# A change to a kernel

A Trainium2 kernel in raw Bass. Each change is traced through the code before it is run; then its result is given, and at the end why.

## The inputs

The reference program's inputs, by name, type and shape:

~~~text
x: float32 [16, 56, 256]
ctx_2048: float32 [16, 1500, 256]
L0_attn_w_qkv: float32 [768, 256]
L0_attn_w_out: float32 [256, 256]
L0_attn_w_c1: float32 [64, 256]
L0_attn_w_c2: float32 [1, 64]
L0_xattn_wq: float32 [256, 256]
L0_xattn_bq: float32 [256]
L0_xattn_wkv: float32 [512, 256]
L0_xattn_bkv: float32 [512]
L0_xattn_wp: float32 [256, 256]
L0_xattn_bp: float32 [256]
L0_ffn_gate_w: float32 [256, 8]
L0_ffn_gate_b: float32 [8]
L0_ffn_w1: float32 [8, 256, 1024]
L0_ffn_b1: float32 [8, 1024]
L0_ffn_w2: float32 [8, 1024, 256]
L0_ffn_b2: float32 [8, 256]
~~~

## The kernel

This version passes the check below. Parts that the changes do not touch are left out, as marked.

~~~python
from contextlib import ExitStack
import math
import numpy as np
import concourse.bass as bass
from concourse import mybir
ALU = mybir.AluOpType
ACT = mybir.ActivationFunctionType
AX = mybir.AxisListType
F32 = mybir.dt.float32
F32R = mybir.dt.float32r
BF16 = mybir.dt.bfloat16
F16 = mybir.dt.float16
U32 = mybir.dt.uint32
I32 = mybir.dt.int32
B, S, D = 16, 56, 256
M = 1500
H, DH = 16, 16
E, F = 8, 1024
P = 128
CH = D // P
SP = 64
TILES = B * SP // P
# ... lines 23 to 29 stand in the diff
CHUNKS, MC = 3, 500
MT = 125
TPC = MC // MT
UNITS = 4 * CHUNKS
FT = F // P
A_STEPS = 15
GT = 2 * B * S // P + E - 1
REGION = B * S // P
XT = E * REGION + GT - 2 * B * S // P
DUMP = XT * P
ROUTE = 14
EARLY = 5
# ... lines 42 to 48 stand in the diff
BANK_O = 5
BANK_KV = 6
XG_BANK, H_BANK = 0, 1
Y_BANKS = (6, 5)
BANK_A = 7
W_BANKS = ((BANK_S + 1, BANK_S + 2), (BANK_T, BANK_T + 1))
def decoder_layer(nc, x_tok, x_T, ctx_T, w_qkv_T, w_out_T, wq, bq_row, w_kv_T, bk_col, bv_row, wp, bp_row,
                  gate_w, gate_b_row, w1, b1, w2, b2, rope_cos, rope_sin, head_mask, pair_mask, causal, ident, iota_row, sel,
                  before, valid, dump, iota_tiles, out):
    with ExitStack() as ctx:
        def sb(name, shape, dt=F32):
            return ctx.enter_context(nc.sbuf_tensor(name, shape, dt))[:]
        def sem(name):
            return ctx.enter_context(nc.semaphore(name))
        ps = ctx.enter_context(nc.psum_tensor("ps", [P, 8, 512], F32))
        id32 = sb("id32", [P, P])
# ... lines 65 to 124 left out
        def sb(name, shape, dt=F32):
            return attention.enter_context(nc.sbuf_tensor(name, shape, dt))[:]
# ... lines 127 to 143 left out
        wkv_lo = sb("wkv_lo", [P, CH, 2 * D], F32R)
        ctx_raw = sb("ctx_raw", [P, 2, CH, MC])
        ctx_hi = sb("ctx_hi", [P, 2, CH, MC], F32R)
        ctx_lo = sb("ctx_lo", [P, 2, CH, MC], F32R)
        k_st = sb("k_st", [KA, 2, PAIRS, M + 4], F16)
        k_two = sb("k_two", [P, CH + 1, 2, MC], F16)
        q_st = sb("q_st", [KS, PAIRS, P], F16)
        v_sb = sb("v_sb", [P, 2, M // MT, H, VW])
        cos_sb = sb("cos_sb", [P, DH])
        sin_sb = sb("sin_sb", [P, 2, DH // 2])
        hmask = sb("hmask", [P, HG])
        causal_sb = sb("causal_sb", [P, SP])
        sel_sb = sb("sel_sb", [P, 32])
        bv_b = sb("bv_b", [P, D])
        bk_sb = sb("bk_sb", [P, CH])
# ... lines 159 to 165 stand in the diff
        a_pT = a_kbd[:, 0].rearrange("p c h s -> p (c h s)").rearrange("p (r n) -> p r n", r=PAIRS)
        qbd = sb("qbd", [KA, 2, PAIRS, 2, S], F16)
        pmask = sb("pmask", [KS, 2])
        a_q3 = a_s[:].rearrange("p h s -> p (h s)")[:, 0:PAIRS * KS].rearrange("p (r i d) -> p r i d", r=PAIRS, i=3)
        a_xq = sb("a_xq", [P, D], BF16)
        a_mx = sb("a_mx", [P, H])
        a_rs = sb("a_rs", [P, H])
        a_sum = sb("a_sum", [P, H])
        a_st = sb("a_st", [P, 6])
        a_mv = sb("a_mv", [P, 2])
        a_ve = sb("a_ve", [P, 1])
        a_pace = sb("a_pace", [P, 1])
        a_rstd = sb("a_rstd", [P, 1])
# ... lines 179 to 185 stand in the diff
        b_s = sb("b_s", [P, 1])
        b_rs = sb("b_rs", [P, 1])
        b_st = sb("b_st", [P, 6])
        b_mv = sb("b_mv", [P, 2])
        b_ve = sb("b_ve", [P, 1])
        b_rstd = sb("b_rstd", [P, 1])
        b_pace = sb("b_pace", [P, 1])
        b_y = sb("b_y", [P, D])
        b_x2 = sb("b_x2", [P, D])
        b_q, b_oq = a_q1, a_xq
        b_x2T = a_t2[:, 0:D].rearrange("p (c n) -> p c n", c=CH)
        b_oqT = a_t2[:, D:D + P].bitcast(BF16).rearrange("p (c n) -> p c n", c=CH)
        staging = pT[:].rearrange("p a m n -> p (a m n)")
        wkv_raw = staging[:, 0:CH * 2 * D].rearrange("p (c n) -> p c n", c=CH)
        spare = v_sb[:, 1].rearrange("p m h d -> p (m h d)")
# ... lines 201 to 209 left out
        sb = whole
# ... lines 211 to 230 left out
        small_in = sem("small_in")
        w_nat_in = sem("w_nat_in")
        x_in = sem("x_in")
        ctx_in = [sem(f"ctx_in{k}") for k in range(2)]
        out_done = sem("out_done")
        set_dve = sem("set_dve")
        set_pe = sem("set_pe")
        set_act = sem("set_act")
        set_pool = sem("set_pool")
        ctx_hi_done = sem("ctx_hi_done")
        ctx_lo_done = sem("ctx_lo_done")
        unit_done = sem("unit_done")
        k_hi_done = sem("k_hi_done")
        unit_out = sem("unit_out")
        s_done = sem("s_done")
# ... lines 246 to 253 stand in the diff
        exp_done = sem("exp_done")
        pv_done = sem("pv_done")
        rsum_done = sem("rsum_done")
        o_read = sem("o_read")
        ones_in = sem("ones_in")
        ones_v = sem("ones_v")
        oT_done = sem("oT_done")
        o_back_done = sem("o_back_done")
        o_done = sem("o_done")
        k_out = [sem(f"k_out{g}") for g in range(CH)]
        k_in = [sem(f"k_in{i}") for i in range(CH + 1)]
        qbd_done = sem("qbd_done")
        a_qk_done = sem("a_qk_done")
        a_rope_mul = sem("a_rope_mul")
        a_rope = sem("a_rope")
# ... lines 269 to 367 left out
        k_dram = nc.dram_tensor("k_dram", (CH + 1, P, 2, MC), F16).ap()
# ... lines 369 to 385 left out
        def home(k, t):
            return BANK_S if t == 0 and k in (2, 4, 6) else BANK_A
# ... lines 388 to 391 left out
        def key_turn(b, c, g):
            n = CHUNKS * b + c
# ... lines 394 to 405 left out
        A_AT_DVE = {s: k for s, k in A_AT.items() if k not in (5, 6, 8)} | {7: 5}
# ... lines 407 to 409 left out
        def _(dve):
# ... lines 411 to 414 left out
            V.tensor_tensor(wkv_lo[:], wkv_raw, wkv_hi[:].bitcast(F32), ALU.subtract).then_inc(set_dve, 1)
            def weights_grid(n):
                a, shape = W_GRID[n], [P, CH, D]
                am, s, rs = w_am[:, :, n], w_s[:, :, n], w_rs[:, :, n]
                V.tensor_reduce(am, w_nat[n], AX.X, ALU.max, apply_absolute_value=True).then_inc(set_dve, 1)
# ... lines 420 to 425 left out
            def weights_int8(n):
# ... lines 427 to 430 left out
                V.tensor_scalar(w_int[n], w_t[n], ROUND + 127.0, ROUND, ALU.min, ALU.subtract).then_inc(set_dve, 1)
                for c in range(CH):
                    V.tensor_scalar(w_diag[n][:, c], id32[:], w_s[:, c, n:n + 1], None, ALU.mult).then_inc(set_dve, 1)
            def ctx_hi_step(b, j, c, first=False):
                k = (CHUNKS * j + c) % 2
                dve.wait_ge(ctx_in[k], 8 * (CHUNKS * b + c - k) + 16)
                if not first:
                    dve.wait_ge(unit_done, UNITS * b + C_FREE[c])
                V.tensor_copy(ctx_hi[:, k], ctx_raw[:, k]).then_inc(ctx_hi_done, 1)
            def unit_step(b, par, u):
                c, g = UNIT[u]
                if g in KEYS:
                    i = key_place(par, c, g)
                    dve.wait_ge(unit_done, UNITS * b + u + 1)
                    dve.wait_ge(k_hi_done, len(KEY_UNITS) * b + KEY_UNITS.index(u) + 1)
                    V.scalar_tensor_tensor(k_two[:, i, 1], ps[:, BANK_KV, 0:MC], bk_sb[:, g:g + 1], k_two[:, i, 0],
                                           ALU.add, ALU.subtract).then_inc(unit_out, 1)
# ... lines 448 to 454 stand in the diff
                    dve.wait_ge(s_part, CHUNKS * (p - 1) + c + 1)
# ... lines 456 to 470 stand in the diff
                V.reciprocal(rsum[:].unsqueeze(2), o[:, :, DH:VW]).then_inc(rsum_done, 1)
                dve.wait_ge(rsum_done, t + 1)
                V.tensor_tensor(o_all[:, t].rearrange("p (h d) -> p h d", h=H), o[:, :, 0:DH],
                                rsum[:].unsqueeze(2).to_broadcast([P, H, DH]), ALU.mult).then_inc(o_read, 1)
                dve.wait_ge(o_read, t + 1)
                V.tensor_tensor(o_all[:, t], o_all[:, t], bv_b[:], ALU.add).then_inc(o_done, 1)
            def a_step(k, t):
                if k == 0:
                    dve.wait_ge(a_qk_done, t + 1)
                    qk = ps[:, BANK_A].rearrange("p (h d) -> p h d", d=DH)
                    V.tensor_tensor(a_t1.rearrange("p (h d) -> p h d", d=DH), qk,
                                    cos_sb[:].unsqueeze(1).to_broadcast([P, 2 * H, DH]), ALU.mult).then_inc(a_rope_mul, 1)
                    qk2 = ps[:, BANK_A].rearrange("p (h i e) -> p h i e", i=DH // 2, e=2)
                    t2 = a_t2.rearrange("p (h i e) -> p h i e", i=DH // 2, e=2)
                    for e in range(2):
# ... lines 486 to 494 left out
                elif k == 5:
                    dve.wait_ge(a_exp_done, t + 1)
                    V.tensor_reduce(a_sum[:], a_p.rearrange("p (h s) -> p h s", h=H), AX.X, ALU.add).then_inc(a_sum_done, 1)
# ... lines 498 to 502 left out
                elif k == 9:
# ... lines 504 to 515 left out
                    V.tensor_scalar(a_x1, a_y, a_mv[:, 0:1], a_rstd[:], ALU.subtract, ALU.mult).then_inc(a_x1_done, 1)
                elif k == 10:
                    dve.wait_ge(a_x1_done, t + 1)
                    V.tensor_reduce(a_am[:], a_x1, AX.X, ALU.max, apply_absolute_value=True).then_inc(a_quant, 1)
# ... lines 520 to 528 left out
                    V.tensor_scalar(a_xq[:], a_q1, ROUND, None, ALU.subtract).then_inc(a_xq_done, 1)
# ... lines 530 to 536 left out
                elif k in (13, 14):
                    h = k - 13
                    dve.wait_ge(a_qhi_done, 2 * t + h + 1)
                    low = q_st[2 * PD:KS, 4 * h:4 * h + 4]
                    V.tensor_tensor(low, ps[2 * PD:KS, BANK_A].rearrange("p (r n) -> p r n", r=4), low,
                                    ALU.subtract).then_inc(a_qlo_done, 1)
            def a_tail(k, t):
                if k == 4:
                    dve.wait_ge(a_masked, 2 * t + 2)
                    V.tensor_reduce(a_mx[:], a_s, AX.X, ALU.max).then_inc(a_max_done, 1)
                    dve.wait_ge(a_max_done, t + 1)
                    V.tensor_tensor(a_s, a_s, a_mx[:].unsqueeze(2).to_broadcast([P, H, SP]), ALU.subtract).then_inc(a_sub_done, 1)
            def first_shift(half):
                hs = slice(HG * half, HG * half + HG)
                dve.wait_ge(a_masked, half + 1)
                V.tensor_reduce(a_mx[:, hs], a_s[:, hs], AX.X, ALU.max).then_inc((h0_max, a_max_done)[half], 1)
                dve.wait_ge((h0_max, a_max_done)[half], 1)
                V.tensor_tensor(a_s[:, hs], a_s[:, hs], a_mx[:, hs].unsqueeze(2).to_broadcast([P, HG, SP]),
                                ALU.subtract).then_inc((h0_sub, a_sub_done)[half], 1)
            def first_division(half):
# ... lines 557 to 559 left out
                V.tensor_reduce(a_sum[:, hs], p, AX.X, ALU.add).then_inc((h0_sum, a_sum_done)[half], 1)
# ... lines 561 to 570 left out
            def b_step(k, t):
# ... lines 572 to 579 left out
                elif k == 6:
# ... lines 581 to 588 left out
                    V.tensor_tensor(r_gap[:], r_top[:, 1:2], r_top[:, 0:1], ALU.subtract).then_inc(route, 1)
# ... lines 590 to 597 left out
                elif k == 7:
# ... lines 599 to 605 left out
                    V.tensor_reduce(r_slot[:], r_prod[:], AX.X, ALU.add).then_inc(route, 1)
# ... lines 607 to 612 left out
            def b_tail(k, t):
                if k == 0:
                    dve.wait_ge(o_done, t + 1)
                    o = o_all[:, bass.ds(t, 1)].rearrange("p a n -> p (a n)")
                    V.tensor_reduce(b_am[:], o, AX.X, ALU.max, apply_absolute_value=True).then_inc(b_grid, 1)
# ... lines 618 to 623 left out
                elif k == 1:
                    dve.wait_ge(b_grid, 5 * t + 4)
                    V.tensor_scalar(b_q, b_q, ROUND - 127.0, ROUND + 127.0, ALU.max, ALU.min).then_inc(b_grid, 1)
                    dve.wait_ge(b_grid, 5 * t + 5)
                    V.tensor_scalar(b_oq[:], b_q, ROUND, None, ALU.subtract).then_inc(b_oq_done, 1)
                elif k == 2:
                    dve.wait_ge(b_sum, 3 * t + 1)
                    V.tensor_tensor(b_y, b_y, bp_b[:], ALU.add).then_inc(b_sum, 1)
                    dve.wait_ge(b_sum, 3 * t + 2)
                    V.tensor_tensor(b_y, b_y, x1_all[:, bass.ds(t, 1)].rearrange("p a n -> p (a n)"), ALU.add).then_inc(b_sum, 1)
                    dve.wait_ge(b_sum, 3 * t + 3)
                    V.bn_stats(b_st[:], b_y).then_inc(b_ln, 1)
                    dve.wait_ge(b_ln, 3 * t + 1)
                    V.memset(b_pace[:], 0.0)
                    V.bn_aggr(b_mv[:], b_st[:]).then_inc(b_ln, 1)
                    dve.wait_ge(b_ln, 3 * t + 2)
                    V.tensor_scalar(b_ve[:], b_mv[:, 1:2], EPS, None, ALU.add).then_inc(b_ln, 1)
                elif k == 3:
# ... lines 642 to 648 stand in the diff
                V.tensor_scalar(p_back[:, 2:3], p_back[:, 0:1], -1.0, float((TILES + 1) * P - 1), ALU.mult, ALU.add).then_inc(tail_set, 1)
                dve.wait_ge(tail_set, 3)
                V.tensor_scalar(rows_all[:, :, D], iota_t[:, 0:TILES], float(P), p_back[:, 1:2], ALU.mult, ALU.add).then_inc(tail_set, 1)
                V.tensor_copy(rows_all[:, :, D + 3], zeros[:, 0:TILES]).then_inc(tail_set, 1)
            n = [0]
            def own(ins):
                ins.then_inc(p_dve, 1)
                n[0] += 1
            def settle():
                dve.wait_ge(p_dve, n[0])
            def ends_of(counts):
                src = counts
                for i, step in enumerate((1, 2, 4)):
                    own(V.tensor_tensor(scan_e[:, i % 2, 4:], scan_e[:, src, 4:], scan_e[:, src, 4 - step:4 + E - step], ALU.add))
                    settle()
                    src = i % 2
                return scan_e[:, src, 4:]
            def early_counts():
# ... lines 667 to 669 left out
                own(V.tensor_scalar(scan_e[:, 2, 4:], n_full[:], ROUND, ROUND, ALU.add, ALU.subtract))
# ... lines 671 to 673 left out
            def early_table():
# ... lines 675 to 679 left out
                own(V.tensor_reduce(e_sum[:, few], e_cmp[:, few], AX.X, ALU.add))
# ... lines 681 to 683 left out
                own(V.tensor_reduce(t_done[:, few], e_done[:, few], AX.X, ALU.add))
                own(V.scalar_tensor_tensor(t_row[:, few], e_sum[:, few], float(REGION), iota_t[:, few], ALU.mult, ALU.add))
                settle()
                own(V.tensor_tensor(r_tab[:, few], t_row[:, few], t_done[:, few], ALU.subtract))
                at["early tiles known"] = n[0]
                own(V.tensor_tensor(shift[:], scan_e[:, 0, 4:], n_full[:], ALU.subtract))
# ... lines 690 to 693 left out
            def late_table():
# ... lines 695 to 699 left out
                own(V.tensor_scalar(n_late[:], n_late[:], ROUND, ROUND, ALU.add, ALU.subtract))
                settle()
                own(V.tensor_tensor(scan_e[:, 2, 4:], n_late[:], taken[:, 0:E], ALU.subtract))
                own(V.tensor_tensor(shift[:], taken[:, 1:E + 1], taken[:, 0:E], ALU.subtract))
                settle()
                own(V.tensor_tensor(n_late[:], shift[:], scan_e[:, 2, 4:], ALU.subtract))
# ... lines 706 to 709 left out
                own(V.tensor_reduce(e_sum[:, late], e_cmp[:], AX.X, ALU.add))
# ... lines 711 to 713 left out
                own(V.tensor_reduce(t_done[:, late], e_done[:], AX.X, ALU.add))
                own(V.scalar_tensor_tensor(t_row[:, late], e_sum[:, late], float(REGION), iota_t[:, few], ALU.mult, ALU.add))
                settle()
                own(V.scalar_tensor_tensor(r_tab[:, late], t_row[:, late], taken[:, 0:1], t_done[:, late], ALU.add, ALU.add))
                at["late tiles known"] = n[0]
            def batch(b, j, t, t_next, units_on, t_before):
                for slot in range(1, PAIRS + 1):
                    at_slot = PAIRS * j + slot
                    ak = A_AT_DVE.get(at_slot, -1)
                    bk = (B_SLOTS if t_next is not None else B_SLOTS_LAST).get(at_slot, -1)
                    bt = (B_TAILS if t_next is not None else B_TAILS_LAST).get(at_slot, -1)
                    bt_behind = (B_TAILS_BEHIND if t_next is not None else B_TAILS_BEHIND_LAST).get(at_slot, -1)
                    if slot < PAIRS or units_on:
                        b_of, p_of = (b, slot) if slot < PAIRS else (b + 1, 0)
                        if units_on:
# ... lines 729 to 740 stand in the diff
                    elif slot == 2 and j == 0:
                        o_step(t - 1)
                    if t_before is not None:
                        b_step(bk, t_before)
                        b_tail(bt, t_before)
                    if units_on:
                        for u in unit_slots(slot):
                            unit_step(b + 1, 1 - j, u)
                    if t_before is not None:
                        b_tail(bt_behind, t_before)
                    if slot == 1 and units_on:
                        ctx_hi_step(b + 1, 1 - j, 1)
                    elif slot == 3 and units_on:
                        ctx_hi_step(b + 1, 1 - j, 2)
                    elif slot == 7 and t_next is not None:
                        ctx_hi_step(b + 2, j, 0)
                    if t_next is not None:
                        a_tail(ak, t_next)
# ... lines 759 to 764 left out
            V.tensor_tensor(ctx_lo[:, 0], ctx_raw[:, 0], ctx_hi[:, 0].bitcast(F32), ALU.subtract).then_inc(ctx_lo_done, 1)
# ... lines 766 to 768 left out
            a_step(0, 0)
            dve.wait_ge(w_nat_in, 32)
            weights_grid(0)
            kbd_part(0)
            weights_int8(0)
            unit_step(0, 0, 2)
            a_step(3, 0)
            first_shift(0)
            a_step(4, 0)
            first_shift(1)
            first_division(0)
            first_division(1)
            ctx_hi_step(0, 0, 2)
            weights_grid(1)
            a_step(9, 0)
            unit_step(0, 0, 5)
# ... lines 785 to 791 stand in the diff
            dve.wait_ge(set_dve, W_SCALED)
            unit_step(0, 0, 6)
            a_step(12, 0)
            weights_int8(1)
            a_step(13, 0)
            unit_step(0, 0, 8)
# ... lines 798 to 804 stand in the diff
                batch(2 * it, 0, it, it + 1, True, it - 1)
                batch(2 * it + 1, 1, it, it + 1, True, it - 1)
            batch(B - 2, 0, TILES - 1, None, True, TILES - 2)
            batch(B - 1, 1, TILES - 1, None, False, TILES - 2)
            def xgT_step(g):
                dve.wait_ge(tx_done, g + 1)
                if g < 2:
                    dve.wait_ge(st_done, CHUNKS * PAIRS * (B - 1))
                V.tensor_copy(xgT[:, g % 2], ps[:, XG_BANK, 0:D].rearrange("p (c n) -> p c n", c=CH)).then_inc(xgT_done, 1)
            def gate(g):
                row, q = xg[:, g % 2], g % 4
                one = slice(q, q + 1)
                if g == EARLY:
                    dve.wait_ge(p_dve, at["late tiles known"])
                if g > EARLY:
                    dve.wait_ge(added, 16 * (g - 3))
# ... lines 821 to 872 left out
            def w2_lo_step(g):
                e = dve.value_load(e_tab[0:1, g:g + 1], min_val=0, max_val=E - 1)
                dve.wait_ge(w2_hi_done, g - EARLY + 1)
                V.tensor_tensor(w2_lo[:, g % 2], w2_sb[:, bass.ds(e, 1)].rearrange("p a f n -> p (a f) n"),
                                w2_hi[:, g % 2].bitcast(F32), ALU.subtract).then_inc(w2_lo_done, 1)
            def h_lo_step(g, fs=slice(0, FT), half=0):
                dve.wait_ge(h_hi_done, g - EARLY + 1 + half)
                V.tensor_tensor(h_lo[:, g % 2, fs], hT[:, g % 2, fs], h_hi[:, g % 2, fs].bitcast(F32),
                                ALU.subtract).then_inc(h_lo_done, 1)
# ... lines 882 to 885 left out
            def y_parts(k):
# ... lines 887 to 890 left out
                V.tensor_tensor(y_lo[:, k], y_sb[:, g % 2], y_hi[:, k].bitcast(F32), ALU.subtract).then_inc(y_lo_done, 1)
# ... lines 892 to 910 left out
            def normalise(q):
                dve.wait_ge(f_rstd, q + 1)
                for t in (2 * q, 2 * q + 1):
                    V.tensor_scalar(o_all[:, t], last_sum(t), mv8[:, t, 0:1], sm[:, 5, t:t + 1],
                                    ALU.subtract, ALU.mult).then_inc(f_out[q], 1)
# ... lines 916 to 931 left out
        def _(sp):
# ... lines 933 to 939 left out
            def load_ctx(b, j, c, first=False):
                if not first:
                    sp.wait_ge(ctx_lo_done, CHUNKS * b + c - 1)
                sp.dma_start(ctx_raw[:, (CHUNKS * j + c) % 2], ctx_T[bass.ds(b, 1), c].rearrange("a p c n -> (a p) c n")).then_inc(ctx_in[(CHUNKS * j + c) % 2], 16)
            def keys(b, par, u):
                c, g = UNIT[u]
                i = key_place(par, c, g)
                sp.wait_ge(unit_out, UNITS * b + u + 1)
                sp.dma_start(k_dram[i], k_two[:, i]).then_inc(k_out[g], 16)
                sp.wait_ge(k_out[g], 16 * (CHUNKS * b + c + 1))
                for r, part in enumerate((0, 1, 0)):
                    sp.dma_start(k_st[PD * r:PD * r + PD, par, 4 * g:4 * g + 4, MC * c:MC * c + MC],
                                 k_dram[i, :, part].rearrange("(r d) n -> d r n", r=4)).then_inc(k_in[i], 16)
            load_ctx(0, 0, 0, True)
            load_x(0, True)
            for dst, src in FOR_DEC:
                sp.dma_start(dst, src[:]).then_inc(dec_in, 16)
            for n, src in enumerate((wq, wp)):
                sp.dma_start(w_nat[n], src[:]).then_inc(w_nat_in, 16)
            load_ctx(0, 0, 1, True)
            for dst, src in SMALL:
# ... lines 961 to 967 stand in the diff
            load_ctx(1, 1, 0)
            keys(0, 0, 2)
            keys(0, 0, 5)
            keys(0, 0, 6)
            load_ctx(1, 1, 1)
            load_x(1)
            keys(0, 0, 8)
            load_ctx(1, 1, 2)
            keys(0, 0, 11)
            def clear(rows, done, it, q):
                sp.dma_start(rows[bass.ds(it, 1), :, 2 * q:2 * q + 2].rearrange("a p e n -> (a p) e n"),
                             zeros[:].unsqueeze(1).to_broadcast([P, 2, XW])).then_inc(done, 16)
            def keep_x2(t, kept):
                sp.wait_ge(b_x2_kept, kept)
                sp.dma_start(sums_tiles[bass.ds(t, 1)].rearrange("a p n -> (a p) n"),
# ... lines 983 to 1008 left out
            sp.wait_ge(ctx_lo_done, CHUNKS * B)
# ... lines 1010 to 1023 left out
            sp.wait_ge(st_done, CHUNKS * PAIRS * (B - 1))
# ... lines 1025 to 1048 left out
            for q in range(TILES // 2):
                two = slice(2 * q, 2 * q + 2)
                sp.wait_ge(f_out[q], 2)
                for j in range(2):
                    sp.dma_start(out_rows[j, :, two], o_all[SP * j:SP * j + S, two]).then_inc(out_done, 16)
            sp.wait_ge(out_done, 16 * TILES)
        @block.gpsimd
        def _(pool):
            nc.gpsimd.memset(ones[:], 1.0).then_inc(set_pool, 1)
            nc.gpsimd.memset(neg_half[:], -0.5).then_inc(set_pool, 1)
            nc.gpsimd.memset(a_vb[:], 0.0).then_inc(set_pool, 1)
            nc.gpsimd.memset(ones16[:], 1.0).then_inc(set_pool, 1)
            nc.gpsimd.memset(zeros[:], 0.0).then_inc(set_pool, 1)
            nc.gpsimd.memset(ohsum[:], 0.0).then_inc(set_pool, 1)
            nc.gpsimd.memset(euler[:], math.e).then_inc(set_pool, 1)
            nc.gpsimd.memset(taken[:, E:E + 1], 0.0).then_inc(set_pool, 1)
            nc.gpsimd.memset(scan_e[:, :, 0:4], 0.0).then_inc(set_pool, 1)
# ... lines 1066 to 1075 stand in the diff
                    pool.wait_ge(unit_done, UNITS * b + C_FREE[c])
                k = (CHUNKS * j + c) % 2
                pool.wait_ge(ctx_hi_done, CHUNKS * b + c + 1)
                for half in range(2):
                    for c2 in range(CH):
                        a = slice(MC // 2 * half, MC // 2 * half + MC // 2)
                        last = nc.gpsimd.tensor_tensor(ctx_lo[:, k, c2, a], ctx_raw[:, k, c2, a], ctx_hi[:, k, c2, a].bitcast(F32),
                                                       ALU.subtract)
                last.then_inc(ctx_lo_done, 1)
            def kbd_step(t, batches=(0, 1)):
                pool.wait_ge(a_qkT_done, t + 1)
                for g in range(CH):
                    for j in batches:
                        nc.gpsimd.tensor_tensor(
                            a_kbd[:, j, g],
# ... lines 1091 to 1098 left out
            def qbd_step(t, j, h, first=False):
                if j == 0:
                    pool.wait_ge(a_qlo_done, 2 * t + h + 1)
                if not first and h == 0:
                    pool.wait_ge(st_done, CHUNKS * PAIRS * (2 * t + j - 1))
                nc.gpsimd.tensor_tensor(
                    qbd[0:KS, j, 4 * h:4 * h + 4],
                    q_st[:, 4 * h:4 * h + 4, SP * j:SP * j + S].unsqueeze(2).to_broadcast([KS, 4, 2, S]),
                    pmask[:].unsqueeze(1).unsqueeze(3).to_broadcast([KS, 4, 2, S]), ALU.mult).then_inc(qbd_done, 1)
            ctx_lo_step(0, 0, 1, True)
            pool.wait_ge(dec_in, 16 * len(FOR_DEC))
            nc.gpsimd.tensor_copy(id16[:], id32[:]).then_inc(set_pool, 1)
            nc.gpsimd.tensor_copy(id_f16[:], id32[:, 0:QW]).then_inc(set_pool, 1)
            kbd_step(0, (1,))
            pool.wait_ge(small_in, 16 * len(SMALL))
            nc.gpsimd.tensor_copy(before16[:], before32).then_inc(set_pool, 1)
# ... lines 1115 to 1123 left out
            def iteration(it, t_before):
# ... lines 1125 to 1132 left out
                if t_before is not None:
# ... lines 1134 to 1187 left out
        def _(act):
# ... lines 1189 to 1195 left out
            def k_hi_step(b, u):
# ... lines 1197 to 1201 left out
                nc.scalar.activation(k_two[:, i, 0], ps[:, BANK_KV, 0:MC], ACT.Identity,
                                     bias=bk_sb[:, g:g + 1]).then_inc(k_hi_done, 1)
            def v_step(b, par, u):
                c, g = UNIT[u]
                m = TPC * c + 2 * (g - 2)
# ... lines 1207 to 1215 left out
            def row_step(b, par, p):
                act.wait_ge(row_done, PAIRS * b + p + 1)
                copy(qbd[KS:KA, par, p].rearrange("p h s -> p (h s)"),
                     ps[KS:KA, BANK_T + CHUNKS * p % 2, TPC * QW:TPC * QW + S].bitcast(F16)).then_inc(row_out, 1)
            def exp_step(b, p, g):
                n = CHUNKS * p + g
                act.wait_ge(st_done, CHUNKS * PAIRS * b + n + 1)
                nc.scalar.activation(pT[0:MT, (PAIRS * b + p) % 3, TPC * g:TPC * g + TPC],
                                     ps[0:MT, BANK_T + n % 2, 0:TPC * QW].rearrange("p (t n) -> p t n", t=TPC),
                                     ACT.Exp).then_inc(exp_done, 1)
            def oT_step(b, half):
                act.wait_ge(pv_done, PAIRS * b + 4 * half + 4)
                copy(oT_sb[:, b % 2, 4 * half:4 * half + 4], ps[:, BANK_O, 0:4 * QW].rearrange("p (c n) -> p c n", c=4)).then_inc(oT_done, 1)
            def a_step(k, t):
                if k == 1:
                    act.wait_ge(a_v_done, t + 1)
                    for j in range(2):
                        for hp in range(2):
                            src = ps[SP * j:SP * j + SP, BANK_A, 0:D].rearrange("p (r h d) -> p r h d", r=PAIRS, h=2)
                            copy(a_vb[SP * hp:SP * hp + SP, :, j, DH * hp:DH * hp + DH], src[:, :, hp]).then_inc(a_vb_done, 1)
                elif k == 2:
                    act.wait_ge(a_tqk_done, t + 1)
                    copy(a_qkT, ps[:, home(k, t)].rearrange("p (c n) -> p c n", c=4)).then_inc(a_qkT_done, 1)
                elif k == 4:
                    act.wait_ge(a_sub_done, t + 1)
                    nc.scalar.activation(a_p, a_p, ACT.Exp).then_inc(a_exp_done, 1)
                elif k in (5, 6):
                    act.wait_ge(a_tp_done, 2 * t + k - 4)
                    copy(a_pT[:, 4 * (k - 5):4 * (k - 5) + 4], ps[:, home(k, t)].rearrange("p (c n) -> p c n", c=4)).then_inc(a_pT_done, 1)
                elif k == 8:
                    act.wait_ge(a_to_done, t + 1)
                    copy(a_oT, ps[:, BANK_A, 0:D].rearrange("p (c n) -> p c n", c=CH)).then_inc(a_oT_done, 1)
                elif k == 9:
                    act.wait_ge(a_x1_done, t + 1)
                    copy(x1_all[:, bass.ds(t, 1)].rearrange("p a n -> p (a n)"), a_x1).then_inc(a_x1_kept, 1)
                elif k == 11:
                    act.wait_ge(a_txq_done, t + 1)
                    copy(a_xqT[:], ps[:, BANK_A].bitcast(BF16)[:, 0:D].rearrange("p (c n) -> p c n", c=CH)).then_inc(a_xqT_done, 1)
                elif k in (13, 14):
                    h = k - 13
                    act.wait_ge(a_tq_done, 2 * t + h + 1)
                    copy(q_st[:, 4 * h:4 * h + 4], ps[0:KS, BANK_A].rearrange("p (r n) -> p r n", r=4)).then_inc(a_qhi_done, 1)
# ... lines 1258 to 1270 left out
            def batch(b, j, t_next, units_on, t_before):
                for slot in range(1, PAIRS + 1):
                    p, even = slot - 1, slot % 2 == 0
                    us = unit_slots(slot) if units_on else []
                    row_step(b, j, p)
# ... lines 1276 to 1283 left out
                    if t_next is not None:
                        a_step(A_AT_ACT.get(PAIRS * j + slot, -1), t_next)
# ... lines 1286 to 1293 left out
                    if t_before is not None:
                        b_step((B_SLOTS if t_next is not None else B_SLOTS_LAST).get(PAIRS * j + slot, -1), t_before)
                    if even:
                        units(b + 1, 1 - j, us[1:])
            act.wait_ge(set_pool, 2)
# ... lines 1299 to 1301 left out
            for k in range(A_STEPS):
# ... lines 1303 to 1308 left out
                elif k == 9:
                    units(0, 0, us[:1])
                    a_step(k, 0)
                    units(0, 0, us[1:])
                else:
                    a_step(k, 0)
# ... lines 1315 to 1368 left out
                if g == GT - 1:
                    h_hi_step(g, slice(4, FT), 1)
                elif g >= EARLY:
                    h_hi_step(g)
            for q in (0, 2):
                act.wait_ge(f_mean, q // 2 + 1)
                act.wait_ge(f_rstd, q + 1)
                for t in (2 * q, 2 * q + 1):
                    nc.scalar.activation(o_all[:, t], last_sum(t), ACT.Identity, bias=sm[:, 6, t:t + 1]).then_inc(f_centre, 1)
                for t in (2 * q, 2 * q + 1):
                    act.wait_ge(f_centre, t + 1 - q)
                    nc.scalar.activation(o_all[:, t], o_all[:, t], ACT.Copy, scale=sm[:, 5, t:t + 1]).then_inc(f_out[q], 1)
        @block.tensor
        def _(pe):
            mm = nc.tensor.matmul
# ... lines 1384 to 1390 stand in the diff
                for g in range(CH):
                    for c in range(CH):
                        last = transpose(ps[:, W_BANKS[n][0]].bitcast(BF16)[:, c * D + g * P:c * D + g * P + P],
                                         w_int[n][:, g, c * P:c * P + P], P)
                last.then_inc(set_pe, 1)
                pe.wait_ge(set_dve, W_INT[n] + 4)
                if n == 1:
                    pe.wait_ge(b1_in, 16)
                    transpose(ps[:, W_BANKS[1][1], D:D + E * FT], b1_nat[:], E * FT)
                mm(ps[:, W_BANKS[n][1], 0:D], ones[:], w_diag[n].rearrange("p c n -> p (c n)"), start=True, stop=True).then_inc(set_pe, 1)
            SPLIT = ((0, 0), (0, 1), (1, 0))
            def unit(b, j, u, first=False):
                c, g = UNIT[u]
                place = (CHUNKS * j + c) % 2
                cs, ws = (ctx_hi, ctx_lo), (wkv_hi, wkv_lo)
                pe.wait_ge(ctx_lo_done, CHUNKS * b + c + 1)
                if not first:
                    pe.wait_ge(unit_out, UNITS * b + u)
                if g < 2:
                    for i, (x, w) in enumerate(SPLIT):
                        for k in range(CH):
                            last = mm(ps[:, BANK_KV, 0:MC], ws[w][:, k, P * g:P * g + P], cs[x][:, place, k, :],
# ... lines 1413 to 1421 left out
            def scores(b, j, p, first=False):
                if p == 0:
                    for i in (0, 2):
                        pe.wait_ge(k_in[i], 48 * ((CHUNKS * (b + 1) + 1 - i // 2) // 2))
                elif p == 4:
                    pe.wait_ge(k_in[1], 48 * CHUNKS * (b + 1))
                if p % 4 == 0:
                    pe.wait_ge(qbd_done, 2 * b + p // 4 + 1)
                if not first:
                    pe.wait_ge(max_done, PAIRS * b + p)
                for c in range(CHUNKS):
                    last = mm(ps[0:QW, BANK_S + c, 0:MC], qbd[0:KS, j, p].rearrange("p h s -> p (h s)"),
                              k_st[0:KS, j, p, MC * c:MC * c + MC], start=True, stop=True)
                last.then_inc(s_done, 1)
            def scores_by_bank(b, j, p):
                if p == 4:
                    pe.wait_ge(k_in[1], 48 * CHUNKS * (b + 1))
                    pe.wait_ge(qbd_done, 2 * b + 2)
                for c in range(CHUNKS):
                    if p == 1:
                        pe.wait_ge(max_done, PAIRS * b + 1)
                    else:
                        pe.wait_ge(max_part, CHUNKS * (p - 2) + c + 1)
# ... lines 1445 to 1454 stand in the diff
                if g == 0:
                    pe.wait_ge(row_out, PAIRS * b + p + 1)
                if isinstance(b, int) and b == 0 and n == 0:
                    pe.wait_ge(ones_in, 16)
                if not (isinstance(b, int) and b == 0 and n < 2):
                    pe.wait_ge(exp_done, CHUNKS * PAIRS * b + n - 1)
                for i in range(TPC):
                    a = MC * g + MT * i
                    last = mm(ps[:, BANK_T + n % 2, QW * i:QW * i + QW], k_st[:, j, p, a:a + P],
                              qbd[:, j, p].rearrange("p h s -> p (h s)"), start=True, stop=True)
                last.then_inc(st_done, 1)
            def pv(b, j, p):
                if p == 0:
                    pe.wait_ge(unit_out, UNITS * (b + 1))
                    if j == 1:
# ... lines 1470 to 1476 left out
                pe.wait_ge(exp_done, CHUNKS * (PAIRS * b + p + 1))
                for hp in range(2):
                    for m in range(M // MT):
                        i = m % TPC
                        last = mm(ps[32 * i:32 * i + VW, BANK_O, QW * (p % 4) + S * hp:QW * (p % 4) + S * hp + S],
                                  v_sb[0:MT, j, m, 2 * p + hp], pT[0:MT, (PAIRS * b + p) % 3, m, S * hp:S * hp + S],
                                  start=(m < TPC), stop=(m >= M // MT - TPC))
                last.then_inc(pv_done, 1)
            def o_back(t):
                pe.wait_ge(oT_done, 4 * t + 4)
                for h in range(H):
                    for j in range(2):
                        last = mm(ps[SP * j:SP * j + S, BANK_O, VW * h:VW * h + VW], oT_sb[:, j, h // 2, S * (h % 2):S * (h % 2) + S],
                                  sel_sb[:, 0:VW], start=True, stop=True)
                last.then_inc(o_back_done, 1)
            def a_step(k, t, first=False):
# ... lines 1493 to 1558 left out
                elif k in (13, 14):
# ... lines 1560 to 1564 left out
                    for r in range(4):
                        last = transpose(A[0:KS, P * r:P * r + P], a_q3[:, 4 * h + r].rearrange("p i d -> p (i d)"), P)
# ... lines 1567 to 1612 left out
            def batch(b, j, t_next, units_on, t_before):
                for slot in range(1, PAIRS + 1):
                    p, even = slot - 1, slot % 2 == 0
                    us = unit_slots(slot) if units_on else []
                    bk = (B_SLOTS if t_next is not None else B_SLOTS_LAST).get(PAIRS * j + slot, -1)
# ... lines 1618 to 1629 left out
                    if t_next is not None:
                        if t_before is not None:
                            b_over(2 if PAIRS * j + slot == 8 else B_SLOTS.get(PAIRS * j + slot - 1, -1), t_before)
                        a_step(A_AT.get(PAIRS * j + slot, -1), t_next)
# ... lines 1634 to 1637 left out
                    if even:
                        if t_before is not None:
                            b_step(bk, t_before, t_next is not None)
                        for u in us[1:]:
                            unit(b + 1, 1 - j, u)
                    else:
                        for u in us:
                            unit(b + 1, 1 - j, u)
                        for q in (p - 2, p - 1):
                            if q >= 0:
                                pv(b, j, q)
                            elif b > 0:
                                pv(b - 1, 1 - j, PAIRS + q)
                        if t_before is not None:
                            b_step(bk, t_before, t_next is not None)
                        if t_next is None and PAIRS * j + slot == 11:
                            mm(ps[:, BANK_KV, 0:E], ones16[:], oh16[:], start=True, stop=False)
# ... lines 1655 to 1661 stand in the diff
            unit(0, 0, 0, True)
            pe.wait_ge(dec_in, 16 * len(FOR_DEC))
            for k in range(A_STEPS):
                a_step(k, 0, True)
                if k == 5:
                    weights_step(0)
                for u in FIRST_UNITS.get(k, ()):
                    unit(0, 0, u)
            weights_step(1)
            unit(0, 0, 9)
            pe.wait_ge(set_act, 2)
            scores(0, 0, 0, True)
            unit(0, 0, 10)
            pe.wait_ge(set_act, 4)
            pe.wait_ge(b1_out, 1)
# ... lines 1677 to 1685 left out
            def tx(g):
                if g == 0:
                    pe.wait_ge(max_done, PAIRS * B)
# ... lines 1689 to 1800 left out
def dump_rows():
    row, tile, choice = np.ogrid[0:P, 0:TILES, 0:2]
    return np.where(row % SP < S, 0, DUMP + (choice * TILES + tile) * P + row).astype(np.float32)
def tables():
# ... lines 1805 to 1811 left out
    pair = (np.arange(KS)[:, None] % PD // DH == np.arange(2)[None, :]).astype(np.float32)
    causal = np.where(np.arange(SP)[None, :] <= (np.arange(P) % SP)[:, None], 0.0, MASKED).astype(np.float32)
    return {"rope_cos": cos, "rope_sin": np.ascontiguousarray(sin_pair), "head_mask": head, "pair_mask": pair, "causal": causal,
            "ident": np.eye(P, dtype=np.float32), "sel": np.tile(np.eye(32, dtype=np.float32), (P // 32, 1)),
            "before": np.triu(np.ones((P, P), np.float32), 1),
            "valid": (np.arange(P) % SP < S).astype(np.float32).reshape(P, 1), "dump": dump_rows(),
            "iota_tiles": np.ascontiguousarray(np.broadcast_to(np.arange(GT, dtype=np.float32), (P, GT))),
            "iota_row": np.ascontiguousarray(np.broadcast_to(np.arange(E, dtype=np.float32), (P, E)))}
def kernel(x, ctx_2048, L0_attn_w_qkv, L0_attn_w_out, L0_attn_w_c1, L0_attn_w_c2, L0_xattn_wq, L0_xattn_bq,
# ... lines 1821 to 1829 left out
    xp[:, :S] = np.asarray(x)
    xp = xp.reshape(TILES, P, D)
    ct = np.asarray(ctx_2048).reshape(B, CHUNKS, MC, CH, P).transpose(0, 1, 4, 3, 2)
# ... lines 1833 to 1848 left out
    out = nc.dram_tensor("out", (B, S, D), F32, kind="ExternalOutput").ap()
# ... lines 1850 to 1852 left out
~~~

## The check

Each version is built for the chip and then run in the instruction-level simulator with its race detector on. The run must end, and the outputs must be finite and agree with the reference within bounds. A version can fail by a data race, a semaphore race, a deadlock, NaN or inf, wrong values, a read of memory that it has not written, or a refusal by the build. The simulator fills memory that was never written with NaN and refuses most reads of bytes that still belong to an earlier tile.

## Change 1, to the kernel above

~~~diff
--- before.py
+++ after.py
@@ -23,7 +23,7 @@
 HG = P // DH
 PD = 2 * DH
 KS = 3 * PD
-KA = KS + 2
+KA = KS + 1
 PAIRS = H // 2
 QW = 2 * S
 VW = DH + 1
@@ -42,7 +42,6 @@
 XW = D + 4
 EPS = 1e-5
 ROUND = 12582912.0
-SHIFT = 4096.0
 MASKED = -1e30
 BANK_S = 0
 BANK_T = 3
@@ -159,7 +158,7 @@
         pT = sb("pT", [P, 3, M // MT, QW])
         oT_sb = sb("oT_sb", [P, 2, PAIRS, QW])
         id_f16 = sb("id_f16", [P, QW], F16)
-        nm_row = sb("nm_row", [P, KA], F16)
+        nm_row = sb("nm_row", [P, KS + 2], F16)
         a_t2 = sb("a_t2", [P, 2 * D])
         a_p = a_s[:].rearrange("p h s -> p (h s)")
         a_q1 = sb("a_q1", [P, D])
@@ -179,7 +178,7 @@
         a_am = sb("a_am", [P, 1])
         a_sx = sb("a_sx", [P, 1])
         a_rsx = sb("a_rsx", [P, 1])
-        negmax = sb("negmax", [P, 1])
+        sb("beside_part", [P, 1])
         neg_part = sb("neg_part", [P, CHUNKS])
         rsum = sb("rsum", [P, H])
         b_am = sb("b_am", [P, 1])
@@ -246,8 +245,6 @@
         max_done = sem("max_done")
         s_part = sem("s_part")
         max_part = sem("max_part")
-        nm_hi_done = sem("nm_hi_done")
-        nm_lo_done = sem("nm_lo_done")
         row_done = sem("row_done")
         row_out = sem("row_out")
         st_done = sem("st_done")
@@ -448,7 +445,7 @@
             def max_step(b, p):
                 n = PAIRS * b + p + 1
                 dve.wait_ge(s_done, n)
-                V.tensor_reduce(negmax[0:QW], ps[0:QW, BANK_S:BANK_S + CHUNKS, 0:MC], AX.XY, ALU.max,
+                V.tensor_reduce(nm_row[0:QW, KS:KA], ps[0:QW, BANK_S:BANK_S + CHUNKS, 0:MC], AX.XY, ALU.max,
                                 negate=True).then_inc(max_done, 1)
             def max_by_bank(b, p):
                 for c in range(CHUNKS):
@@ -456,15 +453,8 @@
                     V.tensor_reduce(neg_part[0:QW, c:c + 1], ps[0:QW, BANK_S + c, 0:MC], AX.X, ALU.max,
                                     negate=True).then_inc(max_part, 1)
                 dve.wait_ge(max_part, CHUNKS * p)
-                V.tensor_reduce(negmax[0:QW], neg_part[0:QW], AX.X, ALU.min).then_inc(max_done, 1)
                 dve.wait_ge(row_done, PAIRS * b + p)
-            def row_halves(b, p):
-                n = PAIRS * b + p + 1
-                dve.wait_ge(max_done, n)
-                V.tensor_scalar(nm_row[0:QW, KS:KS + 1], negmax[0:QW], 1.0 / SHIFT, None, ALU.mult).then_inc(nm_hi_done, 1)
-                dve.wait_ge(nm_hi_done, n)
-                V.tensor_scalar(nm_row[0:QW, KS + 1:KA], nm_row[0:QW, KS:KS + 1], SHIFT, negmax[0:QW],
-                                ALU.mult, ALU.subtract).then_inc(nm_lo_done, 1)
+                V.tensor_reduce(nm_row[0:QW, KS:KA], neg_part[0:QW], AX.X, ALU.min).then_inc(max_done, 1)
             def o_step(t):
                 dve.wait_ge(o_back_done, t + 1)
                 o = ps[:, BANK_O, 0:H * VW].rearrange("p (h d) -> p h d", d=VW)
@@ -642,7 +632,7 @@
                     dve.wait_ge(b_rstd_done, t + 1)
                     V.tensor_scalar(b_x2, b_y, b_mv[:, 0:1], b_rstd[:], ALU.subtract, ALU.mult).then_inc(b_x2_done, 1)
             def row_tails():
-                dve.wait_ge(set_pool, 17)
+                dve.wait_ge(set_pool, 16)
                 V.tensor_reduce(p_back[:, 0:1], before16[:], AX.X, ALU.add).then_inc(tail_set, 1)
                 dve.wait_ge(tail_set, 1)
                 V.tensor_scalar(p_back[:, 1:2], p_back[:, 0:1], -1.0, float(P), ALU.mult, ALU.add).then_inc(tail_set, 1)
@@ -729,12 +719,9 @@
                             max_step(b_of, p_of)
                         else:
                             max_by_bank(b_of, p_of)
-                        if ak == 13 and t_next is not None:
-                            a_step(ak, t_next)
-                        row_halves(b_of, p_of)
                     if b == 0 and slot == 1:
                         unit_step(0, 0, 11)
-                    if t_next is not None and ak != 13:
+                    if t_next is not None:
                         a_step(ak, t_next)
                     if slot == 2 and b == 0:
                         row_tails()
@@ -785,7 +772,7 @@
             a_step(10, 0)
             dve.wait_ge(small_in, 16 * len(SMALL))
             dve.wait_ge(set_act, 2)
-            dve.wait_ge(set_pool, 17)
+            dve.wait_ge(set_pool, 16)
             V.tensor_scalar(swq_b[:], swq_b[:], DH ** -0.5, None, ALU.mult).then_inc(set_dve, 1)
             V.tensor_scalar(bq_b[:], bq_b[:], DH ** -0.5, None, ALU.mult).then_inc(set_dve, 1)
             V.tensor_scalar(base8[:], iota8[:], float(REGION * P), None, ALU.mult).then_inc(set_dve, 1)
@@ -798,7 +785,6 @@
             a_step(14, 0)
             ctx_hi_step(1, 1, 0)
             max_step(0, 0)
-            row_halves(0, 0)
             batch(0, 0, 0, 1, True, None)
             batch(1, 1, 0, 1, True, None)
             for it in range(1, TILES - 1):
@@ -961,7 +947,7 @@
                 sp.dma_start(dst, src[:]).then_inc(small_in, 16)
             sp.dma_start(b1_nat[:], b1.rearrange("e (f p) -> (e f) p", p=P)).then_inc(b1_in, 16)
             load_ctx(0, 0, 2)
-            sp.wait_ge(set_pool, 13)
+            sp.wait_ge(set_pool, 12)
             sp.dma_start(k_st[KS:KA].rearrange("p a r n -> p (a r) n")[:, 1:, 0:M],
                          k_st[KS:KA, 0, 0:1, 0:M].to_broadcast([KA - KS, 2 * PAIRS - 1, M])).then_inc(ones_in, 16)
             keys(0, 0, 0)
@@ -1066,10 +1052,8 @@
             nc.gpsimd.memset(nm_row[:], 0.0).then_inc(set_pool, 1)
             nc.gpsimd.memset(k_st[:, :, :, M:M + 4], 0.0).then_inc(set_pool, 1)
             pool.wait_ge(set_pool, 11)
-            nc.gpsimd.memset(k_st[KS:KA, 0, 0, 0:M], -1.0).then_inc(set_pool, 1)
+            nc.gpsimd.memset(k_st[KS:KA, 0, 0, 0:M], 1.0).then_inc(set_pool, 1)
             pool.wait_ge(set_pool, 12)
-            nc.gpsimd.memset(k_st[KS:KS + 1, 0, 0, 0:M], SHIFT).then_inc(set_pool, 1)
-            pool.wait_ge(set_pool, 13)
             nc.gpsimd.memset(v_sb[:, 0, :, :, DH:VW], 1.0).then_inc(set_pool, 1)
             def ctx_lo_step(b, j, c, first=False):
                 if not first:
@@ -1384,7 +1368,7 @@
             def transpose(dst, src, n):
                 return nc.tensor.transpose(dst, src, (id16 if src.dtype == BF16 else id32)[0:n, 0:n])
             def weights_step(n):
-                pe.wait_ge(set_pool, 16)
+                pe.wait_ge(set_pool, 15)
                 if n == 1:
                     pe.wait_ge(set_act, 2)
                 pe.wait_ge(set_dve, W_INT[n] + 2)
@@ -1445,10 +1429,10 @@
                     mm(ps[0:QW, BANK_S + c, 0:MC], qbd[0:KS, j, p].rearrange("p h s -> p (h s)"),
                        k_st[0:KS, j, p, MC * c:MC * c + MC], start=True, stop=True).then_inc(s_part, 1)
             def shift_row(b, p):
-                pe.wait_ge(nm_lo_done, PAIRS * b + p + 1)
+                pe.wait_ge(max_done, PAIRS * b + p + 1)
                 if not (isinstance(b, int) and b == 0 and p == 0):
                     pe.wait_ge(exp_done, CHUNKS * (PAIRS * b + p) - 1)
-                nc.tensor.transpose(ps[0:KA, BANK_T + CHUNKS * p % 2, TPC * QW:TPC * QW + S].bitcast(F16), nm_row[0:QW],
+                nc.tensor.transpose(ps[0:KA, BANK_T + CHUNKS * p % 2, TPC * QW:TPC * QW + S].bitcast(F16), nm_row[0:QW, 0:KA],
                                     id_f16[0:QW]).then_inc(row_done, 1)
             def scores_T(b, j, p, g):
                 n = CHUNKS * p + g
@@ -1655,7 +1639,7 @@
                             mm(ps[:, BANK_KV, 0:E], ones16[:], ohsum[:], start=False, stop=True).then_inc(count_early, 1)
                     scores_T(b, j, p, 2)
             pe.wait_ge(set_dve, 2)
-            pe.wait_ge(set_pool, 14)
+            pe.wait_ge(set_pool, 13)
             for c in range(4):
                 last = mm(ps[:, BANK_O, QW * c:QW * c + QW], ones[:], ones[:, 0:QW], start=True, stop=True)
             last.then_inc(set_pe, 1)
~~~

### Trace

**Step 1. The hunks in order.**
- `KA = KS + 1`: KS = 96, so KA goes from 98 to 97. This sets partitions of `k_st` and `qbd`, and the rows of the transpose output and of the `row_step` copy.
- `SHIFT` goes.
- `nm_row` keeps 98 F16 columns.
- `negmax` becomes an unnamed `[P, 1]` block, `beside_part`.
- Semaphores `nm_hi_done` and `nm_lo_done` go.
- `max_step` now reduces straight into `nm_row[0:QW, KS:KA]`, F16.
- `max_by_bank` waits for `row_done`, then reduces `neg_part` into `nm_row`. `row_halves` goes.
- `set_pool` waits: 17→16 twice on DVE, 13→12 on SP, 16→15 and 14→13 on PE.
- `batch` loses the early `a_step(13)` and `row_halves`; the prologue loses `row_halves(0, 0)`.
- Pool writes 1.0 in one row of `k_st` instead of -1.0 and SHIFT in two.
- `shift_row` waits on `max_done` and transposes `nm_row[0:QW, 0:KA]`.

**Step 2. Does the arithmetic still subtract the maximum?** Before, hi = negmax/4096 times 4096, plus (hi·4096 − negmax) times −1, gave negmax. Now `k_st` row 96 holds 1.0 and `qbd` row 96 holds fp16(negmax). `negate=True` gives −max for one bank or all three. By bank, the minimum of the three negated maxima is also −max. The sign is right.

**Step 3. Does fp16 rounding of the shift spoil the result?** A maximum near 20 rounds by at most about 0.008. One `qbd` column serves all twelve key tiles of a query and head, so every exponential is scaled by the same factor. `o_step` divides by `o[:, :, DH:VW]`, the sum from the ones column of `v_sb`, and that sum carries the same factor. It cancels. Overflow needs a score above 65504, which scores scaled by `DH ** -0.5` should not approach. Exp arguments stay near zero at the top. Values agree.

**Step 4. Pool counts.** `ones` 1, `neg_half` 2, `a_vb` 3, `ones16` 4, `zeros` 5, `ohsum` 6, `euler` 7, `taken` 8, `scan_e` 9, `nm_row` 10, the `k_st` pad 11. After the wait for 11, the 1.0 row is 12. After the wait for 12, the `v_sb` ones are 13. Then `id16` 14, `id_f16` 15, `before16` 16.
SP waits for 12, which only the row memset can supply, since Pool held it behind 11. PE's 13 is the `v_sb` ones, and its 15 covers `id16` and `id_f16`. DVE's 16 covers `before16`. Each printed wait moved by one with its producer. `act.wait_ge(set_pool, 2)` lies before the removed increment. A hidden wait of 17 would hang if nothing more increments; none is printed.

**Step 5. Bytes written before reads.** `scores_T` reads all 97 rows of `k_st`. Row 96 of pair place 0 comes from the memset; the other 15 come from the SP DMA, whose two sides are [1, 15, 1500]. `ones_in` of 16 guards the first `scores_T`. Columns 1500 to 1503 come from the pad memset; the last slice is 1375 to 1502.
`qbd` row 96 comes from `row_step`, whose PSUM source is partition 96, 112 F16 elements. The transpose reads `nm_row` columns 0 to 95 as zero (memset 10) and 96 from DVE. Column 97 is no longer read. Nothing is unwritten.

**Step 6. Legality.** The transpose input is [112, 97], the identity [112, 112], and the output [97, 112] at word 448 through 503 of the bank. The Trainium skill's PSUM page says that a 2-byte transpose writes pairs as 4-byte words. Here each run has 112 elements, even, starting on a word, so every element lands in place. Copies and memsets starting at partition 96 are quadrant-aligned.
The reduction reads one PSUM tensor and writes F16 to SBUF at byte 192, aligned to the element. Could a low-precision check refuse it? The operations are max and min, which accumulate no sum; only the final value is rounded. The printed lines do not show the builder's test, so a little risk stays.

**Step 7. Can the new write hit a transpose still reading `nm_row`?** `max_step(b, p)` waits `s_done` ≥ 8b+p+1. The old writer `row_halves` ran after the same wait plus `max_done`, which is DVE's own increment and reveals nothing about PE. So the new write has the same PE ordering as the old first half. PE's order of `shift_row(p-1)` and `scores(p)` is in the left-out lines 1618 to 1629. If the shift comes first, `s_done` covers it, since matmuls complete in program order. One slot also had `a_step(13)` in between, but the other fifteen had no such help.
In the last batch, p = 1 waits `row_done` ≥ 121, p = 4 waits 124, p = 7 waits 127. Each is the previous transpose, and the wait now stands ahead of the `nm_row` reduction. That is ordered.

**Step 8. The producer side.** `shift_row(0, 0)` needs `max_done` ≥ 1, a middle one (b = 7, p = 3) needs 60, the last needs 128. Each `max_step` or `max_by_bank` makes one increment of `max_done`, now on the instruction that writes `nm_row`. `scores` and `tx` use the same counts as before. `row_done` ≥ 121 needs only the transpose for p = 0, which needs `max_done` ≥ 121, already issued by `max_step(15, 0)`. No cycle appears.

**Step 9. Which waits disappeared with `row_halves`?** It waited for `max_done` ≥ n on DVE, which also settled the read of `neg_part`. Now `max_by_bank(p+1)` may write `neg_part[:, 0:1]` behind the final reduction of p with no own-engine wait. Is that hazardous? It is a write after a read on one FIFO engine. The writer must first wait `s_part` and consume 500 PSUM elements, while the earlier reader takes three elements. The VectorE page also has the next operation wait for the pipe to drain, and its warning concerns reads after writes, where stale data was measured. The read of `neg_part` after its writes keeps `max_part` ≥ 3p. Whether the detector flags a same-engine write after read is not printed; in-order execution makes it benign.

**Step 10. The moved `a_step(13)`.** It now follows `max_step` directly, as before, except where `b == 0 and slot == 1` inserts `unit_step(0, 0, 11)`. Step 13 is a late step of fifteen, so slot 1 is improbable, though `A_AT` is left out. Its own waits on `a_qhi_done` are intact.

**Step 11. Weighing.** No certain fault was met. The riskiest new access is the F16 write by `max_step` into `nm_row`, closed by `dve.wait_ge(s_done, n)` and, by bank, by `dve.wait_ge(row_done, PAIRS * b + p)`. Remaining doubts are a race report on `neg_part` or `nm_row`, then a refusal of the F16 reduction. The forecast is a pass.

Verdict before the run: it passes the check (chance of passing: 80 in 100).

### Result

The version failed with a data race.

~~~text
RaceCondition: Single-core race (core 0)
WRITE(neg_part) without proper synchronization with prior op READ(neg_part) which is DVE instruction #728, but this WRITE is only synchronized with DVE instructions through #727.
Prior Instruction I-1607 : DVE TensorReduce wait:S[row_done]>=121 out=[dt.float16@nm_row_set+96:[[98, 112], [1, 1]]] in=[dt.float32@neg_part_set:[[3, 112], [1, 3]]] op=AluOpType.min axis=AxisListType.X  update:S[max_done]++1
Current Instruction I-1612 : DVE TensorReduce wait:S[s_part]>=4 out=[dt.float32@neg_part_set:[[3, 112], [1, 1]]] in=[dt.float32@ps_set:[[4096, 112], [1, 500]]] op=AluOpType.max axis=AxisListType.X negate=True  update:S[max_part]++1
~~~

## Trying a fix

Step 9 found this pair but called it benign. I-1607 is p = 1's minimum (`row_done` >= 121); I-1612 is p = 2's first write (`s_part` >= 4). The reader is DVE #728, and sync reaches #727. DVE must await that minimum's `max_done`, PAIRS * b + p + 1, as `row_halves` did.

~~~diff
--- before.py
+++ after.py
@@ -456,4 +456,5 @@
                 dve.wait_ge(row_done, PAIRS * b + p)
                 V.tensor_reduce(nm_row[0:QW, KS:KA], neg_part[0:QW], AX.X, ALU.min).then_inc(max_done, 1)
+                dve.wait_ge(max_done, PAIRS * b + p + 1)
             def o_step(t):
                 dve.wait_ge(o_back_done, t + 1)
~~~

The wait makes each minimum finish before DVE goes on, so the next write to `neg_part` follows its read. For p = 1 the count is 122 and for p = 7 it is 128, both supplied by the reduction just issued, so no deadlock arises. `max_step` writes `nm_row` behind `s_done`, whose matmuls waited for the previous `max_done`. The remaining risk is a second race or wrong values in the tail, which the first fault hid. A pass is likely. Chance of passing: 88 in 100.

The patched version passed the check.

The pass confirms that the wait supplies the missing order; the patched version was not run on a chip. The patch cures the fault and keeps the change. It gives up DVE starting other work before each by-bank minimum finishes. After p = 7 no printed write to `neg_part` needs it. The same wait at the top of `max_by_bank`, for PAIRS * b + p, would also order the next write, but was not run. The wait on the previous `max_done` behind `s_done` orders the two writes of `nm_row`; that the transpose between them has read it rests on the order of PE's instructions in lines left out, and the passing run reports no race there.

## Why change 1 failed

The rule that decides the case comes from the message: the checker wants a semaphore path, or an explicit drain, even between two DVE instructions that conflict on the same buffer. A path through PE does not supply it here. The matmul behind the count of `s_part` waits in `scores_by_bank` only for `max_part` ≥ 1, at p = 2, c = 0. Where PE runs `shift_row(b, 1)`, which waits for `max_done` ≥ 122, is in lines left out; that it gave no path before this matmul follows from the message, which has DVE synchronized only through #727. DVE's own wait for `max_part` ≥ 3 covers the bank writes of p = 1, not the minimum that reads them.

Before the change, `dve.wait_ge(max_done, n)` in `row_halves` stood between each minimum and the next write to `neg_part`.

On a chip harm is unlikely: the Trainium skill's PSUM page calls the VectorE queue strict FIFO, and its VectorE page reports stale data measured only for reads after writes. That is an inference, not run.

The trace in hindsight. Step 9 reached the exact pair and closed it wrongly. It saw that `max_by_bank(p+1)` "may write `neg_part[:, 0:1]` behind the final reduction of p with no own-engine wait", then set FIFO order against it and called the hazard benign. The check fails on a data race as its detector sees it, so whether the chip would be harmed did not decide the verdict.

The kernel before the change puts DVE waits between its own DVE instructions, for example `dve.wait_ge(max_part, CHUNKS * p)` and `dve.wait_ge(max_done, n)`. Removing one of these called for a search for another path, and `pe.wait_ge(max_part, CHUNKS * (p - 2) + c + 1)` does not give one.

Step 9 also leaned on the DRAIN. The VectorE page calls it a start-to-start gap, not a data-visibility fence, and adds that a next operation that is not held starts earlier. Step 11 then named the F16 write into `nm_row` as the riskiest new access, though the unordered one was the write to `neg_part`, and ranked the doubt below a pass. It also called the `nm_row` access closed by `dve.wait_ge(s_done, n)`, although step 7 had found that this depends on PE's order in the left-out lines.

To carry over. When a removed block held an engine's wait on its own semaphore, find the next write to each buffer that the signalled instruction read, and the next read or write of each buffer that it wrote. On VectorE, require a semaphore path from that instruction, or from a later compute instruction of VectorE, to each of them, which may also run through another engine, or an explicit drain between them. Under this checker, queue order on VectorE does not count as one.
